# A change to a kernel

A Trainium2 kernel in Tile for eight cores. Each change is traced through the code before it is run; then its result is given, and at the end why.

## The inputs

From the reference program:

~~~python
kernel_name = 'mk_sandwich_d2_jaxref_r8_5852d9'
~~~

The reference program's inputs, by name, type and shape, before any split over the cores:

~~~text
L0_attn_x: bfloat16 [4, 512, 256]
L0_attn_Wq: bfloat16 [256, 2048]
L0_attn_Wk: bfloat16 [256, 2048]
L0_attn_Wv: bfloat16 [256, 2048]
L0_attn_Wo: bfloat16 [2048, 256]
L0_attn_betas: bfloat16 [1, 16, 1, 128]
L0_ffn_router_w: bfloat16 [8, 256]
L0_ffn_w_gate_up: bfloat16 [8, 256, 1024]
L0_ffn_w_down: bfloat16 [8, 512, 256]
L0_ffn_shared_gate_up: bfloat16 [256, 1024]
L0_ffn_shared_down: bfloat16 [512, 256]
L1_attn_Wq: bfloat16 [256, 256]
L1_attn_Wk: bfloat16 [256, 256]
L1_attn_Wv: bfloat16 [256, 256]
L1_attn_Wo: bfloat16 [256, 256]
L1_ffn_weight: bfloat16 [256, 256]
L1_ffn_scale_weight: bfloat16 [256]
L1_ffn_bias: bfloat16 [256]
~~~

## The kernel

This version passes the check below.

~~~python
import contextlib
import ml_dtypes
import numpy as np
import concourse.bass as bass
import concourse.tile as tile
from concourse import mybir
F32 = mybir.dt.float32
BF16 = mybir.dt.bfloat16
F16 = mybir.dt.float16
ALU = mybir.AluOpType
ACTF = mybir.ActivationFunctionType
AX = mybir.AxisListType
PSUM = bass.MemoryType.PSUM
NH = 8
EPS = 1e-5
CAP = 64.0
QSCALE = float(128 ** -0.5)
NEG = -1e30
def input_shard_spec():
    ab = ("core_a", "core_b")
    return {
        "L0_attn_x": (ab, None, None),
        "L0_attn_Wq": (None, "hbm"),
        "L0_attn_Wk": (None, "hbm"),
        "L0_attn_Wv": (None, "hbm"),
        "L0_attn_betas": (None, "hbm", None, None),
    }
def _consts():
    ident = np.eye(128, dtype=np.float32)
    p = np.arange(128)
    t = np.arange(64)
    mask = np.where(t[None, :] <= (p % 64)[:, None], 0.0, NEG).astype(np.float32)
    mask8 = np.tile(mask, (1, 8))
    ind = np.zeros((128, 4, 8), np.float32)
    for tt in range(4):
        for j in range(8):
            ind[:, tt, j] = ((tt * 128 + p) // 64 < j)
    cb = np.concatenate([ident, mask8, ind.reshape(128, 32)], axis=1).astype(ml_dtypes.bfloat16)
    tri = (p[:, None] < p[None, :]).astype(np.float32)
    base = np.tile(np.arange(512, dtype=np.float32)[None, :], (128, 1))
    ch = np.concatenate([ident, base, tri, np.ones((128, 128))], axis=1).astype(np.float16)
    return cb, ch
def kernel(tc: tile.TileContext, ins: dict, outs: list) -> None:
    nc = tc.nc
    out = outs[0]
    v, s, g, pe = nc.vector, nc.scalar, nc.gpsimd, nc.tensor
    cb_np, ch_np = _consts()
    cbd = nc.inline_tensor(cb_np)
    chd = nc.inline_tensor(ch_np)
    with tc.sbuf_pool(name="persist", bufs=1) as P, tc.sbuf_pool(name="small", bufs=4) as S, contextlib.ExitStack() as LATE, contextlib.ExitStack() as ATT:
        A = ATT.enter_context(tc.sbuf_pool(name="attn", bufs=1))
        W = ATT.enter_context(tc.sbuf_pool(name="work", bufs=2))
        x_sb = A.tile([128, 4, 256], BF16, name="x_sb")
        xsrc = ins["L0_attn_x"][0].rearrange("(t p) d -> p t d", p=128)
        nc.sync.dma_start(out=x_sb[:, 0:2, :], in_=xsrc[:, 0:2, :])
        nc.scalar.dma_start(out=x_sb[:, 2:4, :], in_=xsrc[:, 2:4, :])
        ch = P.tile([128, 128 + 512 + 256], F16, name="ch")
        nc.sync.dma_start(out=ch[:], in_=chd[:, :])
        cb = P.tile([128, 128 + 512 + 32], BF16, name="cb")
        ident16 = ch[:, 0:128]
        iota512 = ch[:, 128:640]
        tri16 = ch[:, 640:768]
        ones16 = ch[:, 768:896]
        identb = cb[:, 0:128]
        maskb = cb[:, 128:640]
        indb = cb[:, 640:672].rearrange("p (t j) -> p t j", t=4)
        def ldw(n, shape, src, pool=None, tag=None, bufs=None):
            kw = dict(tag=tag, bufs=bufs) if tag else {}
            w = (pool or P).tile(shape, BF16, name=n, **kw)
            nc.sync.dma_start(out=w[:], in_=src)
            return w
        pk2 = lambda a: a.rearrange("(p k) n -> p k n", k=2)
        big = dict(tag="w4k", bufs=7)
        wk = ldw("wk", [128, 2, 1024], pk2(ins["L0_attn_Wk"]), **big)
        nc.sync.dma_start(out=cb[:], in_=cbd[:, :])
        wq = ldw("wq", [128, 2, 1024], pk2(ins["L0_attn_Wq"]), **big)
        beta_bc = A.tile([128, 1024], BF16, name="beta_bc")
        bsrc = ins["L0_attn_betas"].rearrange("a h b d -> (a b) (h d)")
        nc.sync.dma_start(out=beta_bc[:], in_=bsrc.broadcast_to([128, 1024]))
        wv = ldw("wv", [128, 2, 1024], pk2(ins["L0_attn_Wv"]), **big)
        half = nc.sync.snap(nc.sync.partition_id() % 2)
        xres = P.tile([128, 2, 256], BF16, name="xres")
        xr = ins["L0_attn_x"][0].rearrange("(t j h r) d -> h t j r d", t=2, j=4, h=2, r=32)
        for t in range(2):
            nc.sync.dma_start(out=xres[:, t, :], in_=xr[bass.ds(half, 1), t].rearrange("a j r d -> (a j) r d"))
        wo = ldw("wo", [128, 16, 256], ins["L0_attn_Wo"].rearrange("(s p) n -> p s n", p=128))
        rw = ldw("rw", [8, 256], ins["L0_ffn_router_w"][:, :])
        sgu = ldw("sgu", [128, 2, 1024], pk2(ins["L0_ffn_shared_gate_up"]))
        sdn = ldw("sdn", [128, 4, 256], ins["L0_ffn_shared_down"].rearrange("(p c) n -> p c n", c=4))
        wgu, wdn = [], []
        def ldgu(e, pool=None, **kw):
            wgu.append(ldw(f"wgu{e}", [128, 2, 1024], pk2(ins["L0_ffn_w_gate_up"][e]), pool, **kw))
        def lddn(e, pool=None):
            wdn.append(ldw(f"wdn{e}", [128, 4, 256], ins["L0_ffn_w_down"][e].rearrange("(p c) n -> p c n", c=4), pool))
        l1w = []
        for i, n in enumerate(("L1_attn_Wk", "L1_attn_Wv", "L1_attn_Wq", "L1_attn_Wo", "L1_ffn_weight")):
            l1w.append(ldw(f"l1w{i}", [128, 2, 256], ins[n].rearrange("(k p) n -> p k n", p=128)))
        scw = P.tile([128, 2], BF16, name="scw")
        nc.sync.dma_start(out=scw[:], in_=ins["L1_ffn_scale_weight"].rearrange("(k p) -> p k", p=128), allow_slow_non_contiguous=True)
        bias1 = ldw("bias1", [1, 256], ins["L1_ffn_bias"].rearrange("(a n) -> a n", a=1))
        for e in range(4):
            ldgu(e, **big)
            if e < 3:
                lddn(e)
        for e in range(4, 7):
            ldgu(e, **big)
        epst = P.tile([128, 1], F32, name="epst")
        v.memset(epst[:], EPS)
        mhalf = P.tile([128, 1], F32, name="mhalf")
        v.memset(mhalf[:], -0.5)
        dummy = P.tile([128, 1], F32, name="dummy")
        def stats(srcs, pool=False):
            n = len(srcs)
            mv = S.tile([128, n, 2], F32, tag="mv", name="mv")
            for i, a in enumerate(srcs):
                st = S.tile([128, 6], F32, tag="st", name="st")
                v.bn_stats(st[:], a)
                v.bn_aggr(mv[:, i, :], st[:])
            if pool:
                r = S.tile([128, n], F32, tag="rs", name="rs")
                g.tensor_scalar(r[:], mv[:, :, 1], 1.0, EPS, ALU.mult, ALU.add)
                g.tensor_tensor(r[:], r[:], mhalf[:], ALU.pow)
                return mv, r
            sd = S.tile([128, n], F32, tag="sd", name="sd")
            s.activation(sd[:], mv[:, :, 1], ACTF.Sqrt, bias=epst[:])
            r = S.tile([128, n], F32, tag="rs", name="rs")
            v.reciprocal(r[:], sd[:])
            return mv, r
        def normalize(dst, src, mv, r, i):
            v.tensor_scalar(dst, src, mv[:, i, 0:1], r[:, i : i + 1], ALU.subtract, ALU.mult)
        csum = [None, None]
        def post_ln(op, xin, xout, t, last=False, pool=False):
            mv, r = stats([op], pool)
            c = S.tile([128, 1], F32, tag=f"cs{t}", name="cs")
            g.tensor_tensor(c[:], mv[:, 0, 0:1], r[:], ALU.mult)
            if csum[t] is not None:
                c2 = S.tile([128, 1], F32, tag=f"cs{t}", name="cs")
                g.tensor_tensor(c2[:], csum[t][:], c[:], ALU.add)
                c = c2
            csum[t] = c
            if last:
                o = S.tile([128, 256], F32, tag="olast", name="olast")
                v.tensor_scalar(o[:], op, r[:], c[:], ALU.mult, ALU.subtract)
                v.tensor_tensor(xout, o[:], xin, ALU.add)
            else:
                v.scalar_tensor_tensor(xout, op, r[:], xin, ALU.mult, ALU.add)
        xnT = P.tile([128, 2, 512], F16, name="xnT")
        attT = P.tile([128, 8, NH, 64], BF16, name="attT")
        x1 = P.tile([128, 2, 256], F32, name="x1")
        xn2 = P.tile([128, 2, 256], F16, name="xn2")
        xn2T = P.tile([128, 2, 256], F16, name="xn2T")
        l1T = [P.tile([128, 2, 256], BF16, name=f"l1T{i}") for i in range(5)]
        rwT = P.tile([128, 2, 8], BF16, name="rwT")
        hTs = [P.tile([128, 4, 128], BF16, name=f"hTs{t}") for t in range(2)]
        xs = P.tile([128, 2, 256], F16, name="xs")
        iota8 = P.tile([128, 8], mybir.dt.uint32, name="iota8")
        v.tensor_copy(iota8[:], iota512[:, 0:8])
        p1s = [P.tile([128, 512], F16, name=f"p1{t}") for t in range(2)]
        ohs = [P.tile([128, 8], F16, name=f"oh{t}") for t in range(2)]
        slots = [P.tile([128, 1], F32, name=f"slot{t}") for t in range(2)]
        ranks = [P.tile([128, 1], F32, name=f"rank{t}") for t in range(2)]
        most = P.tile([1, 1], mybir.dt.int32, name="most")
        with (
            tc.tile_pool(name="pp", bufs=4, space=PSUM) as PP,
            tc.tile_pool(name="pm", bufs=1, space=PSUM) as PM,
        ):
            scf = P.tile([128, 2], F32, name="scf")
            g.tensor_copy(scf[:], scw[:])
            s.activation(dummy[:], epst[:], ACTF.Sqrt)
            for t in range(4):
                mv, r = stats([x_sb[:, t, :]])
                xn = W.tile([128, 256], F16, tag="xn", bufs=2, name="xn")
                normalize(xn[:], x_sb[:, t, :], mv, r, 0)
                tp = PM.tile([128, 2, 128], F16, tag="tp", bufs=2, name="tp")
                for k in range(2):
                    pe.transpose(tp[:, k, :], xn[:, k::2], ident16)
                s.copy(xnT[:, :, t * 128 : (t + 1) * 128], tp[:])
            s.activation(dummy[:], r[:], ACTF.Exp)
            qT = A.tile([128, NH, 512], BF16, name="qT")
            kT = A.tile([128, NH, 512], BF16, name="kT")
            sk = A.tile([128, 4, NH, 128], BF16, name="sk")
            sqT = A.tile([128, 4, NH, 128], BF16, name="sqT")
            skT = A.tile([128, 4, NH, 128], BF16, name="skT")
            vb = A.tile([128, 4, 1024], BF16, name="vb")
            vd = A.tile([128, 4, 1024], BF16, name="vd")
            zb = A.tile([128, NH, 8], BF16, name="zb")
            pT = A.tile([128, 4, NH, 64], F16, name="pT")
            rk = A.tile([128, 4, NH], F32, name="rk")
            nrk = A.tile([128, 4, NH], F32, name="nrk")
            rqb = A.tile([128, 4, NH], BF16, name="rqb")
            rq = A.tile([128, 4, NH], F32, name="rq")
            obetab = A.tile([128, 1024], BF16, name="obetab")
            betab = beta_bc
            memp = [PM.tile([128, 4, 128], F32, name=f"memp{i}") for i in range(2)]
            mems, nsk, nA = [None] * 8, [None] * 4, [None] * 8
            t4 = lambda a: a.rearrange("p (t n) -> p t n", t=4)
            def kproj(h):
                ps = PP.tile([128, 512], F32, tag="pp", name="pk")
                for k in range(2):
                    pe.matmul(ps[:], wk[:, k, h * 128 : (h + 1) * 128], xnT[:, k, :], start=(k == 0), stop=(k == 1))
                e = W.tile([128, 512], BF16, tag="e", bufs=3, name="e")
                s.activation(e[:], ps[:], ACTF.Exp)
                e1 = W.tile([128, 512], BF16, tag="e1", name="e1")
                if h % 4 == 3:
                    v.tensor_scalar(kT[:, h, :], ps[:], 1.0, None, ALU.add)
                else:
                    s.activation(kT[:, h, :], ps[:], ACTF.Identity, bias=1.0)
                v.tensor_scalar(e1[:], e[:], 1.0, None, ALU.min)
                v.tensor_tensor(skT[:, :, h, :], t4(e1[:]), t4(kT[:, h, :]), ALU.max)
            def ktrans(h):
                tp = PM.tile([128, 4, 128], BF16, tag="tp", bufs=2, name="tpk")
                for t in range(4):
                    pe.transpose(tp[:, t, :], skT[:, t, h, :], identb)
                v.tensor_copy(sk[:, :, h, :], tp[:])
            qe = [None] * NH
            def qproj(h):
                ps = PP.tile([128, 512], F32, tag="pp", name="pq")
                for k in range(2):
                    pe.matmul(ps[:], wq[:, k, h * 128 : (h + 1) * 128], xnT[:, k, :], start=(k == 0), stop=(k == 1))
                e = W.tile([128, 512], BF16, tag="e", bufs=3, name="eq")
                s.activation(e[:], ps[:], ACTF.Exp)
                s.copy(qT[:, h, :], ps[:])
                q1 = W.tile([128, 512], BF16, tag="q1", bufs=3, name="q1")
                g.tensor_scalar(q1[:], qT[:, h, :], 1.0, 1.0, ALU.mult, ALU.add)
                qe[h] = (e, q1)
            def qsig(h):
                e, q1 = qe[h]
                e1 = W.tile([128, 512], BF16, tag="e1", name="eq1")
                v.tensor_scalar(e1[:], e[:], 1.0, None, ALU.min)
                v.tensor_tensor(sqT[:, :, h, :], t4(q1[:]), t4(e1[:]), ALU.max)
            def zsums():
                zp = PP.tile([128, NH, 8], F32, tag="pp", name="zp")
                for h in range(NH):
                    for t in range(4):
                        pe.matmul(zp[:, h, :], sk[:, t, h, :], indb[:, t, :], start=(t == 0), stop=(t == 3), skip_group_check=True)
                v.tensor_scalar(zb[:], zp[:], 1.0 / 128, None, ALU.add)
            def denominators(src, dst):
                dp = PP.tile([128, 512], F32, tag="pp", name="dp")
                for t in range(4):
                    for h in range(NH):
                        c0 = t * 64 + h * 8
                        pe.matmul(dp[:, c0 : c0 + 8], src[:, t, h, :], zb[:, h, :], start=True, stop=True, skip_group_check=True)
                for a in range(2):
                    w = dp[a * 64 : a * 64 + 64, a : a + 264].rearrange("p (t x) -> p t x", x=66)[:, :, 0:64]
                    v.reciprocal(dst[a * 64 : a * 64 + 64, :, :], w.rearrange("p t (h j) -> p t h j", j=8)[:, :, :, 0])
            def mk_nsk(t, eng):
                nsk[t] = A.tile([128, NH, 128], BF16, tag="nsk", bufs=3, name="nsk")
                eng.tensor_tensor(nsk[t][:], sk[:, t], nrk[:, t].unsqueeze(2).broadcast_to([128, NH, 128]), ALU.mult)
            vvs = {}
            def vproj(t, c):
                cs = slice(c * 512, (c + 1) * 512)
                ps = PP.tile([128, 512], F32, tag="pp", name="pv")
                for k in range(2):
                    pe.matmul(ps[:], xnT[:, k, t * 128 : (t + 1) * 128], wv[:, k, cs], start=(k == 0), stop=(k == 1))
                vv = W.tile([128, 512], BF16, tag="vv", bufs=3, name="vv")
                s.copy(vv[:], ps[:])
                v.tensor_tensor(vb[:, t, cs], vv[:], betab[:, cs], ALU.mult)
                (v if c and t < 3 else g).tensor_tensor(vd[:, t, cs], vv[:], obetab[:, cs], ALU.mult)
            def mk_nA(t):
                js = [j for j in (2 * t, 2 * t + 1) if 1 <= j <= 6]
                for j in js:
                    nA[j] = A.tile([128, NH, 128], BF16, tag="nA", bufs=5, name="nA")
                for gg in range(2):
                    tiles = {j: PP.tile([128, 4, 128], F32, tag="pp", name="aps") for j in js}
                    for hh in range(4):
                        h = gg * 4 + hh
                        for j in js:
                            q0 = (j % 2) * 64
                            pe.matmul(tiles[j][:, hh, :], sk[q0 : q0 + 64, t, h, :], nsk[t][q0 : q0 + 64, h, :], start=True, stop=True, skip_group_check=True)
                    for j in js:
                        s.copy(nA[j][:, gg * 4 : gg * 4 + 4, :], tiles[j][:])
            def chain_b(j):
                t, q0 = j // 2, (j % 2) * 64
                for h in range(NH):
                    pe.matmul(memp[h // 4][:, h % 4, :], sk[q0 : q0 + 64, t, h, :], vb[q0 : q0 + 64, t, h * 128 : (h + 1) * 128], start=(j == 0 and h % 4 == 0), stop=False, skip_group_check=True)
            def chain_a(j):
                if j > 0:
                    for h in range(NH):
                        pe.matmul(memp[h // 4][:, h % 4, :], nA[j][:, h, :], mems[j][:, h, :], start=False, stop=False, skip_group_check=True)
                mems[j + 1] = A.tile([128, NH, 128], BF16, tag="mem", bufs=7, name="mem")
                s.copy(mems[j + 1][:, 0:4, :], memp[0][:])
                (s.copy if j > 3 else v.tensor_copy)(mems[j + 1][:, 4:8, :], memp[1][:])
            sms = [None] * 4
            def soft_a(t):
                sc = PP.tile([128, NH, 64], F32, tag="pp", name="sc")
                pe.matmul(sc[:].rearrange("p h n -> p (h n)"), identb, maskb, start=True, stop=False, skip_group_check=True)
                for h in range(NH):
                    for a in range(2):
                        c0 = t * 128 + a * 64
                        pe.matmul(sc[a * 64 : a * 64 + 64, h, :], qT[:, h, c0 : c0 + 64], kT[:, h, c0 : c0 + 64], start=False, stop=(h == NH - 1), skip_group_check=True)
                mx = S.tile([128, NH], F32, tag="mx", name="mx")
                v.tensor_reduce(mx[:], sc[:], AX.X, ALU.max)
                d = W.tile([128, NH, 64], F32, tag="d", bufs=1, name="d")
                v.tensor_tensor(d[:], sc[:], mx[:].unsqueeze(2).broadcast_to([128, NH, 64]), ALU.subtract)
                ex = W.tile([128, NH, 64], F32, tag="ex", bufs=1, name="ex")
                s.activation(ex[:], d[:], ACTF.Exp, scale=QSCALE)
                sms[t] = ex
            def soft_b(t):
                ex = sms[t]
                sm = S.tile([128, NH], F32, tag="sm", name="sm")
                v.tensor_reduce(sm[:], ex[:], AX.X, ALU.add)
                rs = S.tile([128, NH], F32, tag="rsm", name="rsm")
                v.reciprocal(rs[:], sm[:])
                pn = W.tile([128, NH, 64], F16, tag="pn", name="pn")
                g.tensor_tensor(pn[:], ex[:], rs[:].unsqueeze(2).broadcast_to([128, NH, 64]), ALU.mult)
                sms[t] = pn
            def soft_c(t):
                pn = sms[t]
                tp = PM.tile([128, NH, 64], F16, tag="tp", bufs=2, name="tpp")
                for h in range(NH):
                    for a in range(2):
                        q0 = a * 64
                        pe.transpose(tp[q0 : q0 + 64, h, :], pn[q0 : q0 + 64, h, :], ident16[q0 : q0 + 64, q0 : q0 + 64])
                v.tensor_copy(pT[:, t], tp[:])
            def qnorm(t):
                for c in range(2):
                    bp = PP.tile([128, 4, 128], F32, tag="pp", name="bp")
                    for i in range(4):
                        pe.matmul(bp[:, i, :], rqb[:, t, 4 * c + i : 4 * c + i + 1].broadcast_to([128, 128]), identb, start=True, stop=True, skip_group_check=True)
                    v.tensor_tensor(sqT[:, t, 4 * c : 4 * c + 4, :], sqT[:, t, 4 * c : 4 * c + 4, :], bp[:], ALU.mult)
            aps = [None] * 8
            def att_d(j):
                t, q0 = j // 2, (j % 2) * 64
                aps[j] = PP.tile([128, NH, 64], F32, tag="pp", name="attp")
                for h in range(NH):
                    pe.matmul(aps[j][:, h, :], vd[q0 : q0 + 64, t, h * 128 : (h + 1) * 128], pT[q0 : q0 + 64, t, h, :], start=(h == 0), stop=(j == 0), skip_group_check=True)
            def att_m(j):
                t, q0 = j // 2, (j % 2) * 64
                if j > 0:
                    for h in range(NH):
                        pe.matmul(aps[j][:, h, :], mems[j][:, h, :], sqT[:, t, h, q0 : q0 + 64], start=False, stop=True, skip_group_check=True)
                s.copy(attT[:, j], aps[j][:])
            def wo_mm(t, op, s0, s1):
                for sp in range(s0, s1):
                    pe.matmul(op[:], attT[:, t * 4 : t * 4 + 4, :, sp::16], wo[:, sp, :], start=(sp == 0), stop=(sp == 15))
            def wo_tile():
                return PM.tile([128, 256], F32, tag="tp", bufs=2, name="op")
            def ln2(t):
                mv, r = stats([x1[:, t, :]])
                normalize(xn2[:, t, :], x1[:, t, :], mv, r, 0)
                return r
            def tx_ln(t):
                tp = PM.tile([128, 2, 128], F16, tag="tp", bufs=2, name="tpx")
                for k in range(2):
                    pe.transpose(tp[:, k, :], xn2[:, t, k::2], ident16)
                v.tensor_copy(xn2T[:, :, t * 128 : (t + 1) * 128], tp[:])
            def router_a(t):
                lp = PM.tile([128, 8], F32, tag="tp", bufs=2, name="lp")
                for k in range(2):
                    pe.matmul(lp[:], xn2T[:, k, t * 128 : (t + 1) * 128], rwT[:, k, :], start=(k == 0), stop=(k == 1))
                lg = S.tile([128, 8], F32, tag="lg", name="lg")
                v.tensor_copy(lg[:], lp[:])
                m8 = S.tile([128, 8], F32, tag="m8", name="m8")
                v.max(m8[:], lg[:])
                idx = S.tile([128, 8], mybir.dt.uint32, tag="idx", name="idx")
                v.max_index(idx[:], m8[:], lg[:])
                v.tensor_tensor(ohs[t][:], iota8[:], idx[:, 0:1].broadcast_to([128, 8]), ALU.is_equal)
                idf = S.tile([128, 1], F32, tag="idf", name="idf")
                v.tensor_copy(idf[:], idx[:, 0:1])
                return m8, idf
            def router_b(t, idf):
                rp = PM.tile([128, 8], F32, tag="tp", bufs=2, name="rp")
                pe.matmul(rp[:], tri16, ohs[t][:], start=True, stop=(t == 0))
                if t == 1:
                    pe.matmul(rp[:], ones16, ohs[0][:], start=False, stop=True)
                junk = S.tile([128, 8], F32, tag="junk", name="junk")
                rank, slot = ranks[t], slots[t]
                v.scalar_tensor_tensor(junk[:], rp[:], 1.0, ohs[t][:], ALU.mult, ALU.mult, accum_out=rank[:])
                v.scalar_tensor_tensor(slot[:], idf[:], 64.0, rank[:], ALU.mult, ALU.add)
                valid = S.tile([128, 1], F32, tag="valid", name="valid")
                v.tensor_scalar(valid[:], rank[:], CAP, None, ALU.is_lt)
                v.tensor_scalar(p1s[t][:], iota512, slot[:], valid[:], ALU.is_equal, ALU.mult)
            def count_max():
                cp = PM.tile([1, 8], F32, tag="tp", bufs=2, name="cp")
                for t in range(2):
                    pe.matmul(cp[:], ones16[:, 0:1], ohs[t][:], start=(t == 0), stop=(t == 1))
                v.tensor_reduce(most[:], cp[:], AX.X, ALU.max)
            def gate(t, m8):
                gt = S.tile([128, 1], F32, tag="gt", name="gt")
                s.activation(gt[:], m8[:, 0:1], ACTF.Tanh, scale=0.5)
                g2 = S.tile([128, 1], F32, tag="g2", name="g2")
                g.tensor_scalar(g2[:], gt[:], 0.5, 0.5, ALU.mult, ALU.add)
                s.activation(xs[:, t, :], xn2[:, t, :], ACTF.Copy, scale=g2[:])
            def l1prep(i):
                tp = PP.tile([128, 2, 256], BF16, tag="pp", name="tpw")
                for k in range(2):
                    for kk in range(2):
                        pe.transpose(tp[:, kk, k * 128 : (k + 1) * 128], l1w[i][:, k, kk * 128 : (kk + 1) * 128], identb)
                s.copy(l1T[i][:], tp[:])
            def shared_mm(t):
                gp = PP.tile([128, 4, 128], F32, tag="pp", name="gps")
                up = PP.tile([128, 4, 128], F32, tag="pp", name="ups")
                for c in range(4):
                    for ps, c0 in ((gp, 0), (up, 512)):
                        for k in range(2):
                            pe.matmul(ps[:, c, :], sgu[:, k, c0 + c : c0 + 512 : 4], xn2T[:, k, t * 128 : (t + 1) * 128], start=(k == 0), stop=(k == 1), skip_group_check=True)
                return gp, up
            def shared_act(t, gp, up):
                sg = W.tile([128, 4, 128], BF16, tag="e", bufs=3, name="sgs")
                s.activation(sg[:], gp[:], ACTF.Silu)
                v.tensor_tensor(hTs[t][:], up[:], sg[:], ALU.mult)
            with tc.manual_schedule():
                kproj(0)
                kproj(1)
                for h in range(NH):
                    if h + 2 < NH:
                        kproj(h + 2)
                    else:
                        qproj(h + 2 - NH)
                    ktrans(h)
                    if h == 3:
                        s.activation(betab[:], beta_bc[:], ACTF.Tanh, scale=0.5)
                        g.tensor_scalar(obetab[:], betab[:], -0.5, 0.5, ALU.mult, ALU.add)
                        g.tensor_scalar(betab[:], betab[:], 0.5, 0.5, ALU.mult, ALU.add)
                qsig(0)
                qproj(2)
                zsums()
                qsig(1)
                qproj(3)
                denominators(skT, rk)
                v.tensor_scalar(nrk[:], rk[:], -1.0, None, ALU.mult)
                mk_nsk(0, v)
                mk_nsk(1, g)
                vproj(0, 0)
                vproj(0, 1)
                qsig(2)
                qproj(4)
                chain_b(0)
                chain_a(0)
                mk_nA(0)
                qsig(3)
                vproj(1, 0)
                vproj(1, 1)
                qproj(5)
                qsig(4)
                chain_b(1)
                chain_a(1)
                mk_nsk(2, g)
                mk_nA(1)
                qproj(6)
                qsig(5)
                vproj(2, 0)
                chain_b(2)
                chain_a(2)
                mk_nsk(3, g)
                qproj(7)
                qsig(6)
                vproj(2, 1)
                qsig(7)
                chain_b(3)
                chain_a(3)
                mk_nA(2)
                soft_a(0)
                denominators(sqT, rq)
                v.tensor_copy(rqb[:], rq[:])
                chain_b(4)
                chain_a(4)
                vproj(3, 0)
                vproj(3, 1)
                mk_nA(3)
                soft_b(0)
                soft_a(1)
                chain_b(5)
                chain_a(5)
                qnorm(0)
                soft_c(0)
                soft_b(1)
                soft_a(2)
                chain_b(6)
                chain_a(6)
                qnorm(1)
                att_d(0)
                att_d(1)
                att_m(0)
                att_m(1)
                soft_c(1)
                soft_b(2)
                soft_a(3)
                soft_b(3)
                qnorm(2)
                att_d(2)
                att_d(3)
                att_m(2)
                att_m(3)
                soft_c(2)
                qnorm(3)
                s.activation(dummy[:], sms[3][:, 0, 0:1], ACTF.Sqrt)
                tp = PM.tile([128, 2, 8], BF16, tag="tp", bufs=2, name="tpr")
                for k in range(2):
                    pe.transpose(tp[:, k, :], rw[:, k::2], identb[0:8, 0:8])
                v.tensor_copy(rwT[:], tp[:])
                att_d(4)
                att_d(5)
                att_m(4)
                att_m(5)
                soft_c(3)
                op0 = wo_tile()
                wo_mm(0, op0, 0, 16)
                att_d(6)
                att_d(7)
                att_m(6)
                att_m(7)
                post_ln(op0[:], xres[:, 0, :], x1[:, 0, :], 0)
                ln2(0)
                op1 = wo_tile()
                wo_mm(1, op1, 0, 8)
                tx_ln(0)
                wo_mm(1, op1, 8, 12)
                m0, idf0 = router_a(0)
                wo_mm(1, op1, 12, 16)
                router_b(0, idf0)
                post_ln(op1[:], xres[:, 1, :], x1[:, 1, :], 1)
                gu0 = shared_mm(0)
                l1prep(0)
                l1prep(1)
                r1 = ln2(1)
                s.activation(dummy[:], r1[:], ACTF.Silu)
                tx_ln(1)
                m1, idf1 = router_a(1)
                router_b(1, idf1)
                gate(1, m1)
                gate(0, m0)
                gu1 = shared_mm(1)
                count_max()
                shared_act(0, *gu0)
                shared_act(1, *gu1)
                for k in range(2):
                    g.tensor_scalar(l1w[4][:, k, :], l1w[4][:, k, :], scf[:, k : k + 1], 0.0, ALU.mult, ALU.add)
        ATT.close()
        P = LATE.enter_context(tc.sbuf_pool(name="late", bufs=1, reuse_waits="tile"))
        W = LATE.enter_context(tc.sbuf_pool(name="lwork", bufs=2, reuse_waits="tile"))
        ldgu(7, P)
        for e in range(3, 8):
            lddn(e, P)
        x2 = P.tile([128, 2, 256], F32, name="x2")
        x3 = P.tile([128, 2, 256], F32, name="x3")
        xsT = P.tile([128, 2, 512], F16, name="xsT")
        sT = P.tile([128, 4, 2, 128], F16, name="sT")
        with (
            tc.tile_pool(name="p3", bufs=2, space=PSUM, reuse_waits="tile") as P3,
            tc.tile_pool(name="p3s", bufs=1, space=PSUM, reuse_waits="tile") as P3S,
        ):
            facc = [P3S.tile([128, 256], F32, name=f"facc{t}") for t in range(2)]
            def l1prep2(i):
                tp = P3S.tile([128, 2, 256], BF16, tag="tph", name="tpw")
                for k in range(2):
                    for kk in range(2):
                        pe.transpose(tp[:, kk, k * 128 : (k + 1) * 128], l1w[i][:, k, kk * 128 : (kk + 1) * 128], identb)
                s.copy(l1T[i][:], tp[:])
            def gather_x():
                for k in range(2):
                    xp = P3.tile([128, 512], F32, tag=("gp", "up")[k], name="xp")
                    for t in range(2):
                        pe.matmul(xp[:], xs[:, t, k::2], p1s[t][:], start=(t == 0), stop=(t == 1))
                    (v.tensor_copy if k else s.copy)(xsT[:, k, :], xp[:])
            def scatter_T():
                tp = P3S.tile([128, 4, 2, 128], F16, tag="tph", name="sTp")
                for i in range(4):
                    for t in range(2):
                        pe.transpose(tp[:, i, t, :], p1s[t][:, i * 128 : (i + 1) * 128], ident16)
                v.tensor_copy(sT[:], tp[:])
            def shared_down():
                for t in range(2):
                    for c in range(4):
                        pe.matmul(facc[t][:], hTs[t][:, c, :], sdn[:, c, :], start=(c == 0), stop=False, skip_group_check=True)
            hhs, hTe, oes = [None] * 4, [None] * 4, [None] * 4
            def gate_up(i):
                gp = P3.tile([128, 512], F32, tag="gp", name="gp")
                up = P3.tile([128, 512], F32, tag="up", name="up")
                for ps, c in ((gp, 0), (up, 512)):
                    for k in range(2):
                        for a in range(2):
                            e = 2 * i + a
                            pe.matmul(ps[a * 64 : a * 64 + 64, :], xsT[:, k, e * 64 : e * 64 + 64], wgu[e][:, k, c : c + 512], start=(k == 0), stop=(k == 1), skip_group_check=True)
                sg = W.tile([128, 512], BF16, tag="sg", name="sg")
                s.activation(sg[:], gp[:], ACTF.Silu)
                if i == 3:
                    s.activation(dummy[:], sg[:, 0:1], ACTF.Sqrt, bias=epst[:], scale=0.0)
                hhs[i] = W.tile([128, 512], BF16, tag="hh", name="hh")
                v.tensor_tensor(hhs[i][:], up[:], sg[:], ALU.mult)
            def trans_h(i):
                tp = P3S.tile([128, 4, 128], BF16, tag="tph", name="tph")
                for c in range(4):
                    pe.transpose(tp[:, c, :], hhs[i][:, c::4], identb)
                hTe[i] = W.tile([128, 4, 128], BF16, tag="hT", name="hT")
                v.tensor_copy(hTe[i][:], tp[:])
            def down(i):
                op = P3S.tile([128, 256], F32, tag="oe", name="oe")
                for c in range(4):
                    for a in range(2):
                        pe.matmul(op[a * 64 : a * 64 + 64, :], hTe[i][:, c, a * 64 : a * 64 + 64], wdn[2 * i + a][:, c, :], start=(c == 0), stop=(c == 3), skip_group_check=True)
                oes[i] = W.tile([128, 256], BF16, tag="oeb", name="oeb")
                (v.tensor_copy if i > 1 else s.copy)(oes[i][:], op[:])
            def combine(i):
                for t in range(2):
                    pe.matmul(facc[t][:], sT[:, i, t, :], oes[i][:], start=False, stop=(i == 3), skip_group_check=True)
            with tc.manual_schedule():
                gather_x()
                scatter_T()
                shared_down()
                gate_up(0)
                gate_up(1)
                trans_h(0)
                gate_up(2)
                down(0)
                trans_h(1)
                gate_up(3)
                combine(0)
                down(1)
                trans_h(2)
                combine(1)
                down(2)
                trans_h(3)
                combine(2)
                l1prep2(2)
                down(3)
                l1prep2(3)
                combine(3)
                l1prep2(4)
            cnt = nc.values_load(most[0:1, 0:1], min_val=0, max_val=256)
            with tc.If(cnt > int(CAP)):
                with tc.For_i(0, 3, 1):
                    for t in range(2):
                        v.tensor_scalar(slots[t][:], slots[t][:], CAP, None, ALU.subtract)
                        v.tensor_scalar(ranks[t][:], ranks[t][:], CAP, None, ALU.subtract)
                        lo = S.tile([128, 1], F32, tag="ovl", name="ovl")
                        v.tensor_scalar(lo[:], ranks[t][:], 0.0, None, ALU.is_ge)
                        hi = S.tile([128, 1], F32, tag="ovh", name="ovh")
                        v.tensor_scalar(hi[:], ranks[t][:], CAP, lo[:], ALU.is_lt, ALU.mult)
                        v.tensor_scalar(p1s[t][:], iota512, slots[t][:], hi[:], ALU.is_equal, ALU.mult)
                    gather_x()
                    scatter_T()
                    for i in range(4):
                        gate_up(i)
                        trans_h(i)
                        down(i)
                        combine(i)
            for t in range(2):
                post_ln(facc[t][:], x1[:, t, :], x2[:, t, :], t)
        wkT, wvT, wqT, woT, wfT = l1T
        with tc.tile_pool(name="p4", bufs=1, space=PSUM, reuse_waits="tile") as P4:
            xn3 = W.tile([128, 2, 256], F16, name="xn3")
            xn3T = W.tile([128, 2, 256], F16, name="xn3T")
            def ln_T(src, dst, dstT):
                for t in range(2):
                    mv, r = stats([src[:, t, :]])
                    normalize(dst[:, t, :], src[:, t, :], mv, r, 0)
                    tp = P4.tile([128, 2, 128], F16, tag="tp", name="tp4")
                    for k in range(2):
                        pe.transpose(tp[:, k, :], dst[:, t, k * 128 : (k + 1) * 128], ident16)
                    v.tensor_copy(dstT[:, :, t * 128 : (t + 1) * 128], tp[:])
            ln_T(x2, xn3, xn3T)
            pr = []
            for i, w in enumerate((wkT, wvT, wqT)):
                ps = P4.tile([128, 2, 256], F32, name=f"l1p{i}")
                for m in range(2):
                    for k in range(2):
                        pe.matmul(ps[:, m, :], w[:, k, m * 128 : (m + 1) * 128], xn3T[:, k, :], start=(k == 0), stop=(k == 1), skip_group_check=True)
                pr.append(ps)
            ks = W.tile([128, 2, 256], F32, name="ks")
            kv = W.tile([128, 2, 256], F32, name="kv")
            ones = W.tile([128, 256], F32, name="ones")
            g.memset(ones[:], 1.0)
            cum = W.tile([128, 2, 256], F32, name="cum")
            blk = W.tile([128, 2, 8], F32, name="blk")
            mine = W.tile([128, 2, 8], F32, name="mine")
            for m in range(2):
                s.copy(ks[:, m, :], pr[0][:, m, :])
                v.tensor_tensor(kv[:, m, :], ks[:, m, :], pr[1][:, m, :], ALU.mult)
            v.tensor_reduce(blk[:], kv[:].rearrange("p m (j r) -> p m j r", r=32), AX.X, ALU.add)
            for m in range(2):
                v.tensor_tensor_scan(mine[:, m, :], ones[:, 0:8], blk[:, m, :], 0.0, ALU.mult, ALU.add)
            every = W.tile([128, 8, 16], F32, name="every")
            with tc.collective(replica_groups=[list(range(8))], shared_outs=[every[:]], sems=1) as cc:
                (recv,) = cc.sems
                inc = cc.remote_dma_broadcast_einops(every[:], mine[:].rearrange("p m j -> p (m j)"), remote_sem=recv, repeat="R p f -> S p R f")
                cc.wait_inc(recv, inc, acquire=[every[:]])
            for m in range(2):
                v.tensor_tensor_scan(cum[:, m, :], ones[:], kv[:, m, :], 0.0, ALU.mult, ALU.add)
            qs = W.tile([128, 2, 256], BF16, name="qs")
            s.activation(qs[:], pr[2][:], ACTF.Copy, scale=1.0 / 32)
            vh0 = W.tile([128, 2, 256], BF16, name="vh0")
            v.scalar_tensor_tensor(vh0[:], cum[:], 1.0 / 32, pr[2][:], ALU.mult, ALU.mult)
            pid = nc.vector.partition_id()
            vh = nc.vector.snap(pid % 2)
            peer = nc.vector.snap((pid // 2) * 2 + (pid + 1) % 2)
            off = W.tile([128, 2, 9], BF16, name="off")
            g.memset(off[:], 0.0)
            v.tensor_copy(off[:, :, 1:9], every[:, bass.ds(peer, 1), :].rearrange("p a (m j) -> p (a m) j", m=2))
            vh1 = W.tile([128, 2, 256], BF16, name="vh1")
            o4s = []
            for t in range(2):
                op = P4.tile([128, 256], F32, tag=f"o4{t}", name="o4")
                for m in range(2):
                    pe.matmul(op[:], vh0[:, m, t * 128 : (t + 1) * 128], woT[:, m, :], start=(m == 0), stop=False)
                o4s.append(op)
            for m in range(2):
                v.tensor_tensor(
                    vh1[:, m, :].rearrange("p (j r) -> p j r", r=32),
                    qs[:, m, :].rearrange("p (j r) -> p j r", r=32),
                    off[:, m, bass.ds(vh, 8)].unsqueeze(2).broadcast_to([128, 8, 32]),
                    ALU.mult,
                )
            for t in range(2):
                op = o4s[t]
                for m in range(2):
                    pe.matmul(op[:], vh1[:, m, t * 128 : (t + 1) * 128], woT[:, m, :], start=False, stop=(m == 1))
                post_ln(op[:], x2[:, t, :], x3[:, t, :], t)
            xn4 = W.tile([128, 2, 256], F16, name="xn4")
            xn4T = W.tile([128, 2, 256], F16, name="xn4T")
            ln_T(x3, xn4, xn4T)
            onesb = W.tile([1, 128], BF16, name="onesb")
            g.memset(onesb[:], 1.0)
            yalls = []
            for t in range(2):
                op = P4.tile([128, 256], F32, tag=f"o4{t}", name="o5")
                pe.matmul(op[:], onesb[:], bias1[:], start=True, stop=False)
                for k in range(2):
                    pe.matmul(op[:], xn4T[:, k, t * 128 : (t + 1) * 128], wfT[:, k, :], start=False, stop=(k == 1))
                y = W.tile([128, 256], BF16, name=f"y{t}")
                post_ln(op[:], x3[:, t, :], y[:], t, last=True)
                yalls.append(y)
            yall = [W.tile([128, 8, 256], BF16, name=f"yall{t}", bufs=1) for t in range(2)]
            orr = out.rearrange("b (t j h r) d -> t h b j r d", t=2, j=4, h=2, r=32)
            with tc.collective(replica_groups=[list(range(8))], shared_outs=[yall[0][:], yall[1][:]], sems=2) as cc:
                incs = [cc.remote_dma_broadcast_einops(yall[t][:], yalls[t][:], remote_sem=cc.sems[t], repeat="R p f -> S p R f") for t in range(2)]
                for t in range(2):
                    cc.wait_inc(cc.sems[t], incs[t], acquire=[yall[t][:]])
            for t in range(2):
                for R in range(8):
                    (nc.sync, nc.scalar, nc.gpsimd)[R % 3].dma_start(out=orr[t, R % 2, R // 2], in_=yall[t][:, R, :])
~~~

## The check

Each version is built for the chip and then run in the instruction-level simulator with its race detector on. The run must end, and the outputs must be finite and agree with the reference within bounds. A version can fail by a data race, a semaphore race, a deadlock, NaN or inf, wrong values, a read of memory that it has not written, or a refusal by the build. The simulator fills memory that was never written with NaN and refuses most reads of bytes that still belong to an earlier tile. Tile gives a tile its slot at its first write; tiles of one tag take their slots in the order in which the code first writes them, while other ready work may be reordered; a deadlock over slots is found when the kernel is built. The race detector takes semaphore waits and drains, with what follows from them, as order. Queue order serves between TensorE's matmuls and transposes, except in the row-tile case below; on another engine it does not order a compute instruction's write after an earlier compute instruction's read, whatever the distance. It also counts as data races, when nothing orders them, two engines on one PSUM bank and 32-partition quadrant, reads included; two matmuls from different row tiles of one tiling mode into one bank and quadrant; and two Pool instructions in which different Q7 cores both read or both write the same 16 partitions, the cores being counted from each operand's start partition. A wait on an engine's compute instruction covers its earlier compute instructions. Most reads of SBUF or PSUM bytes last written under another tensor's name are refused, padding included.

## Change 1, to the kernel above

~~~diff
--- before.py
+++ after.py
@@ -4,6 +4,8 @@
 import concourse.bass as bass
 import concourse.tile as tile
 from concourse import mybir
+from concourse.libnrt import PhysicalAddress
+from concourse.replica_groups import get_dma_mask_from_physical, logical_to_physical_core_id
 F32 = mybir.dt.float32
 BF16 = mybir.dt.bfloat16
 F16 = mybir.dt.float16
@@ -711,21 +713,29 @@
             ln_T(x3, xn4, xn4T)
             onesb = W.tile([1, 128], BF16, name="onesb")
             g.memset(onesb[:], 1.0)
-            yalls = []
+            yalls = W.tile([128, 2, 256], BF16, name="yalls")
+            z = W.tile([128, 16, 256], BF16, name="z", bufs=1)
+            g.memset(z[:], 0.0)
             for t in range(2):
                 op = P4.tile([128, 256], F32, tag=f"o4{t}", name="o5")
                 pe.matmul(op[:], onesb[:], bias1[:], start=True, stop=False)
                 for k in range(2):
                     pe.matmul(op[:], xn4T[:, k, t * 128 : (t + 1) * 128], wfT[:, k, :], start=False, stop=(k == 1))
-                y = W.tile([128, 256], BF16, name=f"y{t}")
-                post_ln(op[:], x3[:, t, :], y[:], t, last=True)
-                yalls.append(y)
-            yall = [W.tile([128, 8, 256], BF16, name=f"yall{t}", bufs=1) for t in range(2)]
-            orr = out.rearrange("b (t j h r) d -> t h b j r d", t=2, j=4, h=2, r=32)
-            with tc.collective(replica_groups=[list(range(8))], shared_outs=[yall[0][:], yall[1][:]], sems=2) as cc:
-                incs = [cc.remote_dma_broadcast_einops(yall[t][:], yalls[t][:], remote_sem=cc.sems[t], repeat="R p f -> S p R f") for t in range(2)]
-                for t in range(2):
-                    cc.wait_inc(cc.sems[t], incs[t], acquire=[yall[t][:]])
-            for t in range(2):
-                for R in range(8):
-                    (nc.sync, nc.scalar, nc.gpsimd)[R % 3].dma_start(out=orr[t, R % 2, R // 2], in_=yall[t][:, R, :])
+                post_ln(op[:], x3[:, t, :], yalls[:, t, :], t, last=True)
+            ov = out.rearrange("b (m p) d -> p (b m) d", p=128)
+            with tc.collective(replica_groups=[list(range(8))], shared_outs=[z[:]], sems=1) as cc:
+                (recv,) = cc.sems
+                for arm in tc.SwitchCoreId([mybir.EngineType.Pool]):
+                    rank = arm.logical % 8
+                    dst = logical_to_physical_core_id(arm.logical - rank, arm.node_id_4)
+                    pa = PhysicalAddress.from_phys(dst, node_id=arm.node_id_4)
+                    mask = get_dma_mask_from_physical(arm.pa.phys, dst)
+                    inc = 0
+                    for j4 in range(4):
+                        p0, n0 = (j4 % 2) * 64 + (rank % 2) * 32, (rank // 2) * 4 + j4 // 2
+                        cc.remote_dma(z[p0 : p0 + 32, n0 : n0 + 3 : 2, :], yalls[j4 * 32 : j4 * 32 + 32, :, :], remote_sem=recv, pid=pa.pnc, routing_id=pa.rid, dma_engine_mask=mask)
+                    if rank == 0:
+                        inc = sum(bin(get_dma_mask_from_physical(logical_to_physical_core_id(arm.logical + r, arm.node_id_4), dst)).count("1") for r in range(8)) * 4
+                        cc.wait_inc(recv, inc, acquire=[z[:]])
+            nc.sync.dma_start(out=ov[:, 0:8, :], in_=z[:, 0:8, :])
+            nc.scalar.dma_start(out=ov[:, 8:16, :], in_=z[:, 8:16, :])
~~~

### Trace

1. Hunks in order.
 - Imports: adds `PhysicalAddress`, `get_dma_mask_from_physical`, `logical_to_physical_core_id`.
 - Staging: two tiles `y0`, `y1` of [128, 256] become one tile `yalls` [128, 2, 256] in pool `lwork`.
 - Gather buffer: `yall0`, `yall1` of [128, 8, 256] become `z` [128, 16, 256], `bufs=1`, filled by `g.memset(z[:], 0.0)`.
 - Output view: `orr` becomes `ov`, shape [128, 16, 256] over `(b m)`.
 - Collective: a broadcast of each core's rows to all eight cores over two semaphores becomes four `cc.remote_dma` calls per core to one destination `dst`. They use one semaphore `recv`, and `wait_inc` sits under `if rank == 0`.
 - Stores: sixteen DMAs on three queues become two, `nc.sync` for n 0 to 7 and `nc.scalar` for n 8 to 15.

2. Space. The old buffers per partition are 2 x 8 x 256 x 2 = 8192 bytes for `yall`, plus two names x two buffers x 512 = 2048 bytes for `y`. The new ones are 16 x 256 x 2 = 8192 for `z` and two buffers x 1024 = 2048 for `yalls`. The sum does not grow.

3. Writer of `yalls`. `post_ln(op[:], x3[:, t, :], yalls[:, t, :], t, last=True)` ends in `v.tensor_tensor(xout, o[:], xin, ALU.add)`, an SBUF write of 256 bf16 elements. For t = 0 it covers bytes 0 to 511 and for t = 1 bytes 512 to 1023. Each remote DMA reads both halves, so all 1024 bytes of its 32 partitions are written under that name first. Tile derives those waits from the accesses. VectorE may write bf16 to SBUF, so the operand is legal.

4. Does the placement agree with the output layout? The token index is t*256 + j*64 + h*32 + r. In `ov` a token has m = token // 128 = 2t + j // 2 and p = (j % 2)*64 + h*32 + r. With b = rank // 2 and h = rank % 2, n = 4b + 2t + j // 2.
 - First: rank 0, j4 = 0 gives p0 = 0, n0 = 0, n in {0, 2}, which are t = 0 and 1.
 - Middle: rank 3, j4 = 2 gives p0 = 0 + 32, n0 = 4 + 1 = 5, n in {5, 7}. The formula gives 4 + 0 + 1 = 5 and 4 + 2 + 1 = 7.
 - Last: rank 7, j4 = 3 gives p0 = 64 + 32 = 96, n0 = 12 + 1 = 13, n in {13, 15}. The slice 13:16:2 stays inside 16.
 The source rows `j4 * 32 : j4 * 32 + 32` match `xres`, whose partitions run as (j, r). Rank 0 therefore receives each token in its right place, and the 32 pieces tile `z` exactly once.

5. Access patterns of the remote DMA. Both sides take partitions from dim 0 (32 rows), and the later dims step inside the row. This is the form that the Trainium skill's DMA page, "DMA: Bandwidth & Descriptors", asks for. Destination elements are named once each. `ov` merges b and m legally, since 4 x 128 x 256 equals the step of b.

6. Can a remote write race with the local `g.memset(z[:], 0.0)`? The memset is traced before the collective, and `z` is listed in `shared_outs=[z[:]]`. Peers wait for a collective's ready signals, and the receiver's access to the shared output carries the local WAW dependency. How the builder places that signal is not printed. On the printed lines the declaration covers it.

7. Semaphore count. Each sender issues four DMAs with `mask = get_dma_mask_from_physical(arm.pa.phys, dst)`. Rank 0 adds up `bin(...).count("1")` for r = 0 to 7, itself included, and multiplies by 4. The sender and the sum pass (source, dst) in the same order. With c engines in each mask the total is 8 x 4 x c, which is reached only when all engines of all 32 DMAs have posted. A single wait on the full total cannot be met early by a partial mix. That one masked remote DMA posts exactly one increment per engine is not printed. The other ranks get no increment on `recv` and wait for none, so no wait is left unmet there.

8. Read after arrival. On rank 0 `cc.wait_inc(recv, inc, acquire=[z[:]])` is on Pool in the arm, and the SP and ACT stores of `z` come after it as readers of an acquired tile. The two stores touch n 0 to 7 and n 8 to 15 of `out`, so they are disjoint.

9. What do ranks 1 to 7 store? For every arm, `dst = logical_to_physical_core_id(arm.logical - rank, ...)`, so for rank 5 `dst` is the core of rank 0. No DMA targets the `z` of ranks 1 to 7. On those cores the only writer of `z` is `g.memset(z[:], 0.0)`. The stores `nc.sync.dma_start(out=ov[:, 0:8, :], in_=z[:, 0:8, :])` and its `nc.scalar` twin lie outside any condition, so seven of the eight cores write a whole output of zeros. The bytes are written and finite, so NaN and an unwritten read are excluded.

10. Does that matter? Before the change every core held all eight R pieces in `yall` and stored the complete `out`, so each core's output was the full result. Afterwards only rank 0's is. No output spec is printed that would select core 0. The check says that the outputs must agree with the reference, and a zero tensor does not. If only the first core's output were compared, step 4 shows it to be right. The explicit zero fill suggests that the other cores' results were meant to be finite only.

11. Weighing. Layout, space, operand rules and the receive count close. The wait in one arm and the handshake over `shared_outs` rest on unseen builder code, and nothing printed contradicts them. The one concrete departure is certain on every schedule: ranks 1 to 7 output zeros where they formerly output the full result. The forecast is finite but wrong values, with a pass as the main alternative should only the first core's output count.

Verdict before the run: it gives wrong values (chance of passing: 44 in 100).

### Result

The version was refused by the build.

~~~text
AssertionError: expected contiguous dims after the partition dim: ap=[[4096, 32], [512, 2], [1, 256]]
~~~

## Trying a fix

The message lists [step, count] pairs in elements. A row of `z` is 16 x 256 = 4096 elements, so [4096, 32] is the 32 partitions of the destination `z[p0 : p0 + 32, n0 : n0 + 3 : 2, :]`. Its step of 2 slots gives [512, 2], then [1, 256]. Contiguity would need a step of 256. The source `yalls[j4 * 32 : j4 * 32 + 32, :, :]` steps 256 and is contiguous. The fault is the changed line that sends t = 0 and 1 two slots apart, because `z` copies the order m = 2t + j // 2 of `ov`. A repair must make the two halves neighbours. Ordering slots as 4b + 2(j // 2) + t does so and keeps four sends per core and the factor 4 in `inc`; separate sends per t would change both. The stores must then undo the permutation.

~~~diff
--- before.py
+++ after.py
@@ -733,9 +733,10 @@
                     inc = 0
                     for j4 in range(4):
-                        p0, n0 = (j4 % 2) * 64 + (rank % 2) * 32, (rank // 2) * 4 + j4 // 2
-                        cc.remote_dma(z[p0 : p0 + 32, n0 : n0 + 3 : 2, :], yalls[j4 * 32 : j4 * 32 + 32, :, :], remote_sem=recv, pid=pa.pnc, routing_id=pa.rid, dma_engine_mask=mask)
+                        p0, n0 = (j4 % 2) * 64 + (rank % 2) * 32, (rank // 2) * 4 + (j4 // 2) * 2
+                        cc.remote_dma(z[p0 : p0 + 32, n0 : n0 + 2, :], yalls[j4 * 32 : j4 * 32 + 32, :, :], remote_sem=recv, pid=pa.pnc, routing_id=pa.rid, dma_engine_mask=mask)
                     if rank == 0:
                         inc = sum(bin(get_dma_mask_from_physical(logical_to_physical_core_id(arm.logical + r, arm.node_id_4), dst)).count("1") for r in range(8)) * 4
                         cc.wait_inc(recv, inc, acquire=[z[:]])
-            nc.sync.dma_start(out=ov[:, 0:8, :], in_=z[:, 0:8, :])
-            nc.scalar.dma_start(out=ov[:, 8:16, :], in_=z[:, 8:16, :])
+            for sl in range(4):
+                m = (sl % 2) * 2 + sl // 2
+                (nc.sync, nc.scalar)[sl % 2].dma_start(out=ov[:, m : m + 13 : 4, :], in_=z[:, sl : sl + 13 : 4, :])
~~~

The destination becomes [4096, 32], [256, 2], [1, 256], contiguous after the partition. Slots sl = 0, 1, 2, 3 go to m = 0, 2, 1, 3 in each b, so the four stores cover `out` once, and the last slice ends at 16. Space and sends are unchanged. The refusal may have hidden a wrong `recv` total from the masks, and ranks 1 to 7 still store zeros, which fails if their outputs count. A pass is somewhat likelier than not. Chance of passing: 60 in 100.

The patched version passed the check.

The run confirms that the neighbouring slots are accepted, that the count on `recv` is met and that the four stepped stores place the tokens rightly; it was not made on a chip. The patch cures the fault for the check and keeps the four sends, at the price of four stores for two. "A repair must make the two halves neighbours" is too strong: sending each t separately also leaves contiguous operands.

## Why change 1 failed

The deciding rule comes from the message: in this remote DMA the dims after the partition dim must form one contiguous run. It binds the remote send and not every DMA, since the patched version's local stores read `z` with a step of 4 slots and pass. Before the change each broadcast was given a whole tile `yall[t][:]` and a whole tile `yalls[t][:]`, so no slice skipped a slot.

On a chip. The build refuses this version, so no program exists and nothing reaches a chip.

The trace in hindsight. Step 5 went wrong. It saw that "the later dims step inside the row" and accepted the form, testing only the partition rule and unique elements. Step 4 had already written "n in {0, 2}", so the gap of one slot was on the page. What this call accepts was left untested.

Step 9 read the zeros on ranks 1 to 7 rightly, but step 11 made them the fault. The patched version keeps the zero fill, `dst` and stores outside any condition, and passes, so that output is no failure of this check. Step 10 had named that case as the alternative. Step 11 also counted the operand rules as closed, which carried the error of step 5 into the forecast.

Step 8 took `wait_inc` as sitting on Pool. By default it only declares a count. The stores stand after the join, so they wait for the largest count over the arms, and the join pads the other ranks up to it. Step 7 was therefore wrong that the other ranks "wait for none": their stores wait for the same count, and the padding meets it.

To carry over. When a `cc.remote_dma` gets a new destination slice of an SBUF tile, multiply out its access pattern and check that the dims after the partition dim form one contiguous run, because this build refuses a stepped slice there even where the data layout is right.
